# A change to a kernel

A Trainium2 kernel in Tile for eight cores. Each change is traced through the code before it is run; then its result is given, and at the end why.

## The inputs

From the reference program:

~~~python
kernel_name = 'mk_xattn_seq_d1_seqx_r2_7e8176'
_drawn_inputs = setup_float32
def setup_float32(seed: int=0):
    np.random.seed(seed)
    _w = jnp.asarray
    def _rec_inputs():
        import jax
        import jax.numpy as jnp
        _rk = jax.random.key(0)
        x = -0.000125 + 0.9999 * jax.random.normal(jax.random.fold_in(_rk, 1), (16, 100, 512), jnp.float32)
        _lenS = 100 - jax.random.randint(jax.random.fold_in(_rk, 7), (16,), 0, max(1, 100 // 4) + 1, jnp.int32)
        _lenS2 = 722 - jax.random.randint(jax.random.fold_in(_rk, 8), (16,), 0, max(1, 722 // 4) + 1, jnp.int32)
        _ctx_512P = jax.random.normal(jax.random.fold_in(_rk, 11), (16, 16, 256), jnp.float32)
        _ctx_512c = jax.random.dirichlet(jax.random.fold_in(_rk, 511), 0.3 * jnp.ones((16,), jnp.float32), (16, 722))
        _ctx_512t = jnp.einsum('bsk,bkd->bsd', _ctx_512c, _ctx_512P)
        _ctx_512t = _ctx_512t * jax.lax.rsqrt(jnp.mean(jnp.square(_ctx_512t)) + 1e-12) * 0.953939
        ctx_512 = 0.000227908 + 0.99994 * (_ctx_512t + 0.3 * jax.random.normal(jax.random.fold_in(_rk, 611), (16, 722, 256), jnp.float32))
        return (x, ctx_512)
    x, ctx_512 = _rec_inputs()
    def _L0_xattn_setup():
        import jax, jax.numpy as jnp
        import numpy as np
        B, T, E = (8, 2048, 512)
        M, L = (128, 256)
        EPS = 1e-06
        key = jax.random.key(0)
        ks = jax.random.split(key, 5)
        return {'emb': jax.random.normal(ks[0], (B, T, E), dtype=jnp.float32), 'latent': jax.random.normal(ks[1], (B, M, L), dtype=jnp.float32), 'Wq': jax.random.normal(ks[2], (E, E), dtype=jnp.float32) * (1.0 / np.sqrt(E)), 'bq': jnp.zeros((E,), dtype=jnp.float32), 'Wk': jax.random.normal(ks[3], (L, E), dtype=jnp.float32) * (1.0 / np.sqrt(L)), 'bk': jnp.zeros((E,), dtype=jnp.float32), 'Wv': jax.random.normal(ks[4], (L, E), dtype=jnp.float32) * (1.0 / np.sqrt(L)), 'bv': jnp.zeros((E,), dtype=jnp.float32), 'gamma': jnp.ones((E,), dtype=jnp.float32), 'beta': jnp.zeros((E,), dtype=jnp.float32)}
    _L0_xattn_all = _L0_xattn_setup()
    _L0_xattn_in = {k: v for k, v in _L0_xattn_all.items() if k in ('Wq', 'bq', 'Wk', 'bk', 'Wv', 'bv', 'gamma', 'beta')}
    del _L0_xattn_all
    return {'x': x, 'ctx_512': ctx_512, 'L0_xattn_Wq': _L0_xattn_in['Wq'], 'L0_xattn_bq': _L0_xattn_in['bq'], 'L0_xattn_Wk': _L0_xattn_in['Wk'], 'L0_xattn_bk': _L0_xattn_in['bk'], 'L0_xattn_Wv': _L0_xattn_in['Wv'], 'L0_xattn_bv': _L0_xattn_in['bv'], 'L0_xattn_gamma': _L0_xattn_in['gamma'], 'L0_xattn_beta': _L0_xattn_in['beta']}
def setup_float32(seed=0):
    import zlib
    import numpy as np
    out = dict(_drawn_inputs(seed))
    spreads = {'L0_xattn_bq': (0.0, 0.1),
     'L0_xattn_bk': (0.0, 0.1),
     'L0_xattn_bv': (0.0, 0.1),
     'L0_xattn_gamma': (1.0, 0.2),
     'L0_xattn_beta': (0.0, 0.1)}
    factors = {}
    for name, (base, spread) in spreads.items():
        noise = np.random.default_rng([zlib.crc32(name.encode()), seed]).standard_normal(out[name].shape)
        drawn = base * np.exp(spread * noise) if base else spread * noise
        out[name] = jnp.asarray(drawn.astype(out[name].dtype))
    for name, factor in factors.items():
        out[name] = (out[name] * factor).astype(out[name].dtype)
    return out
def setup_inputs():
    return {k: jnp.asarray(v).astype(jnp.bfloat16) for k, v in setup_float32(0).items()}
~~~

## The kernel

This version passes the check below.

~~~python
import math
from contextlib import ExitStack
import concourse.tile as tile
from concourse import bass, mybir
from concourse.libnrt import PhysicalAddress, logical_to_physical_core_id
from concourse.replica_groups import get_dma_mask_from_physical
FP32 = mybir.dt.float32
BF16 = mybir.dt.bfloat16
AF = mybir.ActivationFunctionType
ALU = mybir.AluOpType
AX = mybir.AxisListType
ET = mybir.EngineType
T, E, L, M, NB = 100, 512, 256, 722, 2
NJ = 6
P = 121
FULL = 120
H = E // 2
SCALE = 1.0 / math.sqrt(E)
EPS = 1e-6
ORDER = """
    xs0:D xT0:P xe0:D xT1:P q01:P xs1:A q00:P wt0:P xe1:D we0:A wt1:P xc0:D xc1:D vs2:D q03:P q02:P
    qo00:D q10:P q11:P qp00:P qo01:D we1:A vc2:G ct000:P ce000:D qp01:P qo10:A ct001:P ce001:D ct010:P
    q13:P qe0:A ct011:P q12:P sc00:P ce010:D ce011:D qp10:P vs1:A vs0:A qo11:D ct100:P mx00:D ct101:P
    ex00:A ce100:D ex01:A ce101:D qp11:P sc01:P vc1:G qe1:D mx01:D ex02:A ct111:P ct110:P ce111:A sc10:P
    ex03:A vc0:G ex04:A ra0:D na0:G ce110:D yr0a:P ex05:A mx10:D rb0:D nb0:D sc11:P sa0:G rc0:D wa0:P
    ex10:A nc0:D mx11:D ex11:A ex12:A wb0:P wc0:P ra1:D eu0:D ws0:P yr0b:P ev0:A yr1a:P ex13:A ex14:A
    yv0a:P yv0b:P ex15:A na1:D rb1:D nb1:D rc1:D sq0a:A sq0b:A se0:D sa1:G yg0a:D wa1:P yg0b:D ln0:A
    wb1:P nc1:G ws1:P wc1:P yr1b:P xp0:A ev1:D eu1:A yv1a:P sq1a:A st0a:D st0b:D yv1b:P sq1b:A se1:D
    yg1a:D ln1:A yg1b:D xp1:A st1a:D st1b:D
"""
FIRST_LOADS = "x wq0 wk bv wq1 bq bk"
CTX_LOADS = "c0A c0B wv c1A c1B"
def input_shard_spec():
    return {
        "x": (("core_a", "core_b", "hbm"), None, None),
        "ctx_512": (("core_a", "core_b", "hbm"), None, None),
    }
def _phys_of(logical):
    return PhysicalAddress.from_phys(logical_to_physical_core_id(logical))
def kernel(tc: tile.TileContext, ins: dict, outs: list) -> None:
    nc = tc.nc
    with ExitStack() as st:
        _body(nc, tc, ins, outs, st)
def _body(nc, tc, ins, outs, st):
    x, ctx = ins["x"], ins["ctx_512"]
    wq, wk, wv = ins["L0_xattn_Wq"], ins["L0_xattn_Wk"], ins["L0_xattn_Wv"]
    bq, bk, bv = ins["L0_xattn_bq"], ins["L0_xattn_bk"], ins["L0_xattn_bv"]
    gamma, beta = ins["L0_xattn_gamma"], ins["L0_xattn_beta"]
    out = outs[0]
    sb = st.enter_context(tc.tile_pool(name="sb", bufs=1))
    banks = {n: st.enter_context(tc.tile_pool(name=n, bufs=1, space=bass.MemoryType.PSUM))
             for n in ("T0", "T1", "T2", "S0", "S1", "Y0", "Y1", "A0")}
    def bank(n, shape, dt=FP32):
        return banks[n].tile(shape, dt, name="t" + n)
    def per_b(shape, dt, name):
        return [sb.tile(shape, dt, name=f"{name}{b}") for b in range(NB)]
    x_all = sb.tile([T, NB, E], BF16, name="x_n")
    x_n = [x_all[:, b, :] for b in range(NB)]
    wq_n = [sb.tile([128, 4, 256], BF16, name=f"wq_n{h}") for h in range(2)]
    wk_n = sb.tile([128, 2, E], BF16, name="wk_n")
    wv_n = sb.tile([128, 3, E], BF16, name="wv_n")
    ctx_n = per_b([128, NJ, L], BF16, "ctx_n")
    bqk = sb.tile([128, 2, 2, 2], BF16, name="bqk")
    gam = sb.tile([T, E], BF16, name="gam")
    bet = sb.tile([T, E], BF16, name="bet")
    ident = sb.tile([128, 128], BF16, name="ident")
    ones = sb.tile([128, 128], BF16, name="ones")
    inv128 = sb.tile([128, 128], BF16, name="inv128")
    junk = {"A": sb.tile([128, E], BF16, name="junk_a"), "D": sb.tile([128, E], BF16, name="junk_d")}
    gath = per_b([T, 8, E], BF16, "gath")
    xT = per_b([128, 4, T], BF16, "xT")
    nms = per_b([T, 1], FP32, "nms")
    x_c = per_b([T, E], BF16, "x_c")
    wkT = [sb.tile([128, 2, 2, 128], BF16, name=f"wkT{h}") for h in range(2)]
    qT = [[sb.tile([128, 2, T], BF16, name=f"qT{b}{h}") for h in range(2)] for b in range(NB)]
    qpT = per_b([128, 3, T], BF16, "qpT")
    cT = [[sb.tile([128, 2, 3, 128], BF16, name=f"cT{b}{h}") for h in range(2)] for b in range(NB)]
    w = per_b([P, NJ, T], BF16, "w")
    wn = per_b([P, NJ, T], BF16, "wn")
    nmx = per_b([P, NJ], FP32, "nmx")
    sm = per_b([P, NJ], FP32, "sm")
    rs = per_b([P, NJ], FP32, "rs")
    w01 = per_b([P, T], FP32, "w01")
    w012 = per_b([P, T], BF16, "w012")
    wcT = per_b([128, 3, T], BF16, "wcT")
    wvs = [sb.tile([128, 1], FP32, name=f"wvs{c}") for c in range(3)]
    wv_c = [sb.tile([128, E], BF16, name=f"wv_c{c}") for c in range(3)]
    ss = per_b([T, 2], FP32, "ss")
    sse = per_b([T, 1], FP32, "sse")
    lnv = per_b([T, 1], FP32, "lnv")
    rstd = per_b([T, 1], FP32, "rstd")
    yg = per_b([T, E], BF16, "yg")
    ps = {}
    first = set()
    coll = st.enter_context(tc.collective(replica_groups=[list(range(8))], shared_outs=[g[:, 1:8, :] for g in gath], sems=8))
    def start(key):
        new = key not in first
        first.add(key)
        return new
    def copy(e, dst, src):
        if e == "A":
            nc.scalar.copy(dst, src)
        else:
            nc.vector.tensor_copy(dst, src)
    def tt_bcast(e, dst, src, col, op):
        n = src.shape
        eng = nc.gpsimd if e == "G" else nc.vector
        eng.tensor_tensor(dst, src, col.to_broadcast(list(n)) if len(n) == 2 else col.unsqueeze(2).to_broadcast(list(n)), op)
    def f_xT(e, b):
        ps["xT", b] = pt = bank(f"T{b}", [128, 4, T], BF16)
        for k in range(4):
            nc.tensor.transpose(pt[:, k, :], x_n[b][:, k * 128:(k + 1) * 128], ident[:T, :T])
    def f_xe(e, b):
        copy(e, xT[b][:], ps["xT", b][:])
    def neg_mean(e, dst, src, p):
        if e == "A":
            nc.scalar.activation(junk[e][:p], src, AF.Copy, scale=-1.0 / E, accum_out=dst)
        else:
            nc.vector.tensor_scalar(junk[e][:p], src, -1.0 / E, None, ALU.mult, ALU.add, accum_out=dst)
    def add_col(e, dst, src, col):
        if e == "G":
            tt_bcast(e, dst, src, col, ALU.add)
        else:
            nc.vector.tensor_scalar(dst, src, col, None, ALU.add)
    def f_xs(e, b):
        neg_mean(e, nms[b][:], x_n[b], T)
    def f_xc(e, b):
        add_col(e, x_c[b][:], x_n[b], nms[b][:])
    def f_q(e, b, c):
        h, i = divmod(c, 2)
        if start(("q", b, h)):
            ps["q", b, h] = bank(("S" if b == 0 else "Y") + str(h), [128, 2, T])
        for k in range(4):
            nc.tensor.matmul(ps["q", b, h][:, i, :], wq_n[h][:, k, i::2], xT[b][:, k, :], start=(k == 0), stop=(k == 3))
    def f_qo(e, b, h):
        src = ps["q", b, h]
        if e == "A":
            for i in range(2):
                nc.scalar.activation(qT[b][h][:, i, :], src[:, i, :], AF.Identity, bias=bqk[:, 0, h, i:i + 1])
        else:
            tt_bcast(e, qT[b][h][:], src[:], bqk[:, 0, h, :], ALU.add)
    def f_wt(e, h):
        ps["wt", h] = pt = bank("T2" if h == 0 else "T0", [128, 2, 2, 128], BF16)
        for i in range(2):
            for l in range(2):
                nc.tensor.transpose(pt[:, i, l, :], wk_n[:, l, 256 * h + i:256 * (h + 1):2], ident[:])
    def f_we(e, h):
        copy(e, wkT[h][:], ps["wt", h][:])
    def f_qp(e, b, h):
        if h == 0:
            ps["qp", b] = bank("A0", [128, 3, T])
        pq = ps["qp", b]
        for i in range(2):
            for l in range(2):
                nc.tensor.matmul(pq[:, l, :], wkT[h][:, i, l, :], qT[b][h][:, i, :],
                                 start=(h == 0 and i == 0 and l == 0), stop=False)
            nc.tensor.matmul(pq[:, 2, :], bqk[:, 1, h, i:i + 1].to_broadcast([128, 128]), qT[b][h][:, i, :],
                             start=False, stop=(h == 1 and i == 1))
    def f_qe(e, b):
        if e == "A":
            nc.scalar.mul(qpT[b][:], ps["qp", b][:], SCALE)
        else:
            nc.vector.tensor_scalar(qpT[b][:], ps["qp", b][:], SCALE, None, ALU.mult)
    CT_BANK = {(0, 0, 0): "T1", (0, 0, 1): "T2", (0, 1, 0): "T0", (0, 1, 1): "T1",
               (1, 0, 0): "T2", (1, 0, 1): "T0", (1, 1, 0): "T1", (1, 1, 1): "T2"}
    def f_ct(e, b, h, l):
        ps["ct", b, h, l] = pt = bank(CT_BANK[b, h, l], [128, 3, 122], BF16)
        for i in range(3):
            nc.tensor.transpose(pt[:, i, :P], ctx_n[b][:P, 3 * h + i, l * 128:(l + 1) * 128], ident[:P, :P])
    def f_ce(e, b, h, l):
        copy(e, cT[b][h][:, l, :, :P], ps["ct", b, h, l][:, :, :P])
    def f_sc(e, b, h):
        ps["sc", b, h] = sc = bank(("S" if b == 0 else "Y") + str(h), [128, 3, T])
        for l in range(2):
            for i in range(3):
                nc.tensor.matmul(sc[:, i, :], cT[b][h][:, l, i, :], qpT[b][:, l, :], start=(i == 0 and l == 0), stop=False)
        nc.tensor.matmul(sc[:], inv128[:], qpT[b][:, 2, :].unsqueeze(1).to_broadcast([128, 3, T]), start=False, stop=True)
    def f_mx(e, b, h):
        nc.vector.tensor_reduce(nmx[b][:, 3 * h:3 * h + 3], ps["sc", b, h][:P], AX.X, ALU.max, negate=True)
    def f_ex(e, b, j):
        h, i = divmod(j, 3)
        nc.scalar.activation(w[b][:, j, :], ps["sc", b, h][:P, i, :], AF.Exp, bias=nmx[b][:, j:j + 1],
                             accum_out=sm[b][:, j:j + 1])
    RANGE = {"a": (0, 3), "b": (3, 5), "c": (5, 6)}
    def recip(b, g):
        lo, hi = RANGE[g]
        nc.vector.reciprocal(rs[b][:, lo:hi], sm[b][:, lo:hi])
    def norm(e, b, g):
        lo, hi = RANGE[g]
        if g == "c" and e == "D":
            nc.vector.tensor_scalar(wn[b][:, lo, :], w[b][:, lo, :], rs[b][:, lo:hi], None, ALU.mult)
        else:
            tt_bcast(e, wn[b][:, lo:hi, :], w[b][:, lo:hi, :], rs[b][:, lo:hi], ALU.mult)
    def f_sa(e, b):
        nc.gpsimd.tensor_tensor(w01[b][:], wn[b][:, 0, :], wn[b][:, 1, :], ALU.add)
        nc.gpsimd.tensor_tensor(w012[b][:], w01[b][:], wn[b][:, 2, :], ALU.add)
    left = {(b, l): n for b in range(NB) for l, n in ((0, 4), (1, 12))}
    def acc(b, l, lhs, rhs):
        if start(("wc", b, min(l, 1))):
            if l == 0:
                ps["wc", b, 0] = bank("A0" if b == 0 else "T2", [128, T])
            else:
                ps["wc", b, 1] = bank("T0" if b == 0 else "T1", [128, 2, T])
            s = True
        else:
            s = False
        k = b, min(l, 1)
        left[k] -= 1
        dst = ps["wc", b, 0][:] if l == 0 else ps["wc", b, 1][:, l - 1, :]
        nc.tensor.matmul(dst, lhs, rhs, start=s, stop=(left[k] == 0))
    def wctx(b, g):
        lo, hi = RANGE[g]
        for j in range(lo, hi):
            k = P if j < 2 else FULL
            for l in (1, 2) if g == "a" else (1, 2, 0):
                acc(b, l, ctx_n[b][:k, j, (l - 1) * 128:l * 128] if l else ones[:k, :128], wn[b][:k, j, :])
    def f_ws(e, b):
        acc(b, 0, ones[:P, :128], w012[b][:])
    def f_eu(e, b):
        copy(e, wcT[b][:, 1:3, :], ps["wc", b, 1][:])
    def f_ev(e, b):
        copy(e, wcT[b][:, 0, :], ps["wc", b, 0][:])
    def f_vs(e, c):
        neg_mean(e, wvs[c][:], wv_n[:, c, :], 128)
    def f_vc(e, c):
        add_col(e, wv_c[c][:], wv_n[:, c, :], wvs[c][:])
    def f_yr(e, b, s):
        ps["y", b, s] = bank(("S" if b == 0 else "Y") + str(s), [128, H])
        nc.tensor.matmul(ps["y", b, s][:T], ident[:T, :T], x_c[b][:, s * H:(s + 1) * H], start=True, stop=False)
    def f_yv(e, b, s):
        for l in (1, 2, 0):
            nc.tensor.matmul(ps["y", b, s][:T], wcT[b][:, l, :], wv_c[(2, 0, 1)[l]][:, s * H:(s + 1) * H],
                             start=False, stop=(l == 0))
    def f_sq(e, b, s):
        nc.scalar.activation(junk["A"][:T, :H], ps["y", b, s][:T], AF.Square, scale=1.0 / math.sqrt(E),
                             accum_out=ss[b][:, s:s + 1])
    def f_yg(e, b, s):
        es = slice(s * H, (s + 1) * H)
        nc.vector.tensor_tensor(yg[b][:, es], ps["y", b, s][:T], gam[:, es], ALU.mult)
    def f_se(e, b):
        nc.vector.tensor_scalar(sse[b][:], ss[b][:, 0:1], EPS, None, ALU.add)
    def f_ln(e, b):
        nc.scalar.activation(lnv[b][:], ss[b][:, 1:2], AF.Ln, bias=sse[b][:])
    def f_xp(e, b):
        nc.scalar.activation(rstd[b][:], lnv[b][:], AF.Exp, scale=-0.5)
    def f_st(e, b, s):
        es = slice(s * H, (s + 1) * H)
        nc.vector.scalar_tensor_tensor(gath[b][:, 0, es], yg[b][:, es], rstd[b][:], bet[:, es], ALU.mult, ALU.add)
    steps = {n[2:]: f for n, f in locals().items() if n.startswith("f_")}
    for g in "abc":
        steps["r" + g] = lambda e, b, g=g: recip(b, g)
        steps["n" + g] = lambda e, b, g=g: norm(e, b, g)
        steps["w" + g] = lambda e, b, g=g: wctx(b, g)
    def warm(dst, n):
        nc.tensor.matmul(dst[:, :n * 128].rearrange("p (a b) -> p a b", b=128), ones[:],
                         ones[:].unsqueeze(1).to_broadcast([128, n, 128]), start=True, stop=True)
    with tc.manual_schedule():
        nc.vector.memset(ones[:], 1.0)
        for name in FIRST_LOADS.split():
            if name == "x":
                nc.sync.dma_start(out=x_all[:], in_=x.rearrange("b t e -> t b e"))
            elif name[0] == "x":
                nc.sync.dma_start(out=x_n[int(name[1])], in_=x[int(name[1])])
            elif name == "wk":
                nc.sync.dma_start(out=wk_n[:], in_=wk.rearrange("(c p) f -> p c f", p=128))
            elif name == "bv":
                nc.vector.memset(wv_n[:, 2, :], 0.0)
                nc.sync.dma_start(out=wv_n[0:1, 2, :], in_=bv[:].rearrange("(o f) -> o f", o=1))
            elif name[0] == "b":
                nc.sync.dma_start(out=bqk[:, "qk".index(name[1])],
                                  in_={"bq": bq, "bk": bk}[name][:].rearrange("(h p i) -> p h i", h=2, i=2))
            else:
                h = int(name[2])
                nc.sync.dma_start(out=wq_n[h][:], in_=wq[:, 256 * h:256 * (h + 1)].rearrange("(k p) f -> p k f", p=128))
        nc.scalar.preload_act_table_set("natural_log_exp_and_others")
        nc.gpsimd.memset(ident[:], 0.0)
        nc.gpsimd.affine_select(out=ident[:], in_=ident[:], compare_op=ALU.not_equal, fill=1.0,
                                base=0, pattern=[[-1, 128]], channel_multiplier=1)
        nc.vector.memset(inv128[:], 1.0 / 128)
        for b in range(NB):
            nc.vector.memset(ctx_n[b][96:128, 2:NJ, :], 0.0)
        for name in CTX_LOADS.split():
            if name == "wv":
                nc.sync.dma_start(out=wv_n[:, 0:2, :], in_=wv.rearrange("(c p) f -> p c f", p=128))
            else:
                b, lo = int(name[1]), 0 if name[2] == "A" else 3
                nc.sync.dma_start(out=ctx_n[b][0:FULL, lo:lo + 3, :],
                                  in_=ctx[b, 0:FULL * NJ, :].rearrange("(p j) l -> p j l", j=NJ)[:, lo:lo + 3, :])
        for b in range(NB):
            nc.gpsimd.dma_start(out=ctx_n[b][FULL:P, 0:2, :],
                                in_=ctx[b, FULL * NJ:M, :].rearrange("(p j) l -> p j l", p=1))
        nc.sync.dma_start(out=gam[:], in_=gamma[:].partition_broadcast(T))
        nc.sync.dma_start(out=bet[:], in_=beta[:].partition_broadcast(T))
        for b in range(NB):
            for h in range(2):
                nc.gpsimd.memset(cT[b][h][:, :, :, P:], 0.0)
        wu = bank("Y0", [128, 512])
        for _ in range(5):
            warm(wu, 4)
        for step in ORDER.split():
            name, e = step.split(":")
            k = 1 if name[1].isdigit() else 2
            steps[name[:k]](e, *[int(c) if c.isdigit() else "ab".index(c) for c in name[k:]])
    out_v = out[:, :, :].rearrange("(r b) t e -> b t r e", b=NB)
    pieces = [(0, slice(0, H)), (0, slice(H, E)), (1, slice(0, H)), (1, slice(H, E))]
    for arm in tc.SwitchCoreId([ET.Pool, ET.SP], n=128):
        rank = arm.logical % 8
        pa = [_phys_of(arm.logical - rank + r) for r in range(8)]
        if rank == 0:
            coll.wait_entry_barrier(synchronizes=[])
            n = [bin(get_dma_mask_from_physical(p.phys, arm.pa.phys)).count("1") for p in pa]
            for i, (b, es) in enumerate(pieces):
                if i % 2 == 0:
                    nc.sync.dma_start(out=out_v[b, :, 0, :], in_=gath[b][:, 0, :])
                for g in range(2):
                    lo, hi = (1, 4) if g == 0 else (4, 8)
                    coll.wait_inc(coll.sems[2 * i + g], sum(n[lo:hi]), acquire=[gath[b][:, lo:hi, es]])
                    nc.sync.dma_start(out=out_v[b, :, lo:hi, es], in_=gath[b][:, lo:hi, es])
        else:
            g = 0 if rank < 4 else 1
            for i, (b, es) in enumerate(pieces):
                coll.remote_dma(gath[b][:, rank, es], gath[b][:, 0, es], remote_sem=coll.sems[2 * i + g],
                                pid=pa[0].pnc, routing_id=pa[0].rid,
                                dma_engine_mask=get_dma_mask_from_physical(arm.pa.phys, pa[0].phys))
~~~

## The check

Each version is built for the chip and then run in the instruction-level simulator with its race detector on. The run must end, and the outputs must be finite and agree with the reference within bounds. A version can fail by a data race, a semaphore race, a deadlock, NaN or inf, wrong values, a read of memory that it has not written, or a refusal by the build. The simulator fills memory that was never written with NaN and refuses most reads of bytes that still belong to an earlier tile. Tile gives a tile its slot at its first write; tiles of one tag take their slots in the order in which the code first writes them, while other ready work may be reordered; a deadlock over slots is found when the kernel is built.

## Change 1, to the kernel above

~~~diff
--- before.py
+++ after.py
@@ -18,15 +18,17 @@
 SCALE = 1.0 / math.sqrt(E)
 EPS = 1e-6
 ORDER = """
-    xs0:D xT0:P xe0:D xT1:P q01:P xs1:A q00:P wt0:P xe1:D we0:A wt1:P xc0:D xc1:D vs2:D q03:P q02:P
-    qo00:D q10:P q11:P qp00:P qo01:D we1:A vc2:G ct000:P ce000:D qp01:P qo10:A ct001:P ce001:D ct010:P
-    q13:P qe0:A ct011:P q12:P sc00:P ce010:D ce011:D qp10:P vs1:A vs0:A qo11:D ct100:P mx00:D ct101:P
-    ex00:A ce100:D ex01:A ce101:D qp11:P sc01:P vc1:G qe1:D mx01:D ex02:A ct111:P ct110:P ce111:A sc10:P
-    ex03:A vc0:G ex04:A ra0:D na0:G ce110:D yr0a:P ex05:A mx10:D rb0:D nb0:D sc11:P sa0:G rc0:D wa0:P
-    ex10:A nc0:D mx11:D ex11:A ex12:A wb0:P wc0:P ra1:D eu0:D ws0:P yr0b:P ev0:A yr1a:P ex13:A ex14:A
-    yv0a:P yv0b:P ex15:A na1:D rb1:D nb1:D rc1:D sq0a:A sq0b:A se0:D sa1:G yg0a:D wa1:P yg0b:D ln0:A
-    wb1:P nc1:G ws1:P wc1:P yr1b:P xp0:A ev1:D eu1:A yv1a:P sq1a:A st0a:D st0b:D yv1b:P sq1b:A se1:D
-    yg1a:D ln1:A yg1b:D xp1:A st1a:D st1b:D
+    xs1:D xT0:P xT1:P xe0:D xc1:G q01:P xe1:D q00:P wt0:P vs2:D wt1:P xs0:A q03:P we1:A q02:P vc2:D
+    we0:D q11:P q10:P qo00:D qo01:D qp00:P ct000:P qp01:P ct001:P ct010:P qo10:D q12:P qe0:A ce000:D
+    xc0:G ce001:D vs0:D ce010:A q13:P ct011:P sc00:P vc0:G vs1:A qp10:P ct100:P qo11:D mx00:D ct101:P
+    qp11:P ce011:A ex00:A ce100:D sc01:P ex01:A vc1:G ct111:P ex02:A ce111:A ce101:D ct110:P qe1:D
+    mx01:D ex03:A ra0:D sc10:P ce110:D ex04:A mx10:D ex05:A rb0:D yr0a:P nb0:D rc0:D na0:G yr0c:P nc0:D
+    sc11:P ex10:A wa0:P mx11:D ex11:A yr0d:P wb0:P ex12:A sa0:G wc0:P eu0:A ra1:D ws0:P ev0:D yr1a:P
+    ex13:A ew0:D na1:D yv0c1:P yv0c2:P yv0a2:P yv0c0:P ex14:A yv0a0:P rb1:D ex15:A yv0a1:P sq0c:D
+    yv0d0:P yr1c:P rc1:D yv0d1:P yg0c:D nb1:G sq0a:A yv0d2:P se0:D nc1:D sa1:G wa1:P sq0d:A yg0d:D wb1:P
+    ln0:A wc1:P xp0:A yr1d:P ev1:A eu1:A ws1:P ew1:A yv1c2:P yv1a2:P yv1c1:P yv1a1:P yv1c0:P yv1a0:P
+    yv1d2:P yv1d0:P sq1a:A yg0a:D yv1d1:P st0a:D st0b:D sq1c:D se1:D sq1d:A ln1:A yg1a:D yg1c:D yg1d:D
+    xp1:A st1a:D st1b:D
 """
 FIRST_LOADS = "x wq0 wk bv wq1 bq bk"
 CTX_LOADS = "c0A c0B wv c1A c1B"
@@ -82,10 +84,10 @@
     rs = per_b([P, NJ], FP32, "rs")
     w01 = per_b([P, T], FP32, "w01")
     w012 = per_b([P, T], BF16, "w012")
-    wcT = per_b([128, 3, T], BF16, "wcT")
+    wcT = [[sb.tile([128, T], BF16, name=f"wcT{b}{l}") for l in range(3)] for b in range(NB)]
     wvs = [sb.tile([128, 1], FP32, name=f"wvs{c}") for c in range(3)]
     wv_c = [sb.tile([128, E], BF16, name=f"wv_c{c}") for c in range(3)]
-    ss = per_b([T, 2], FP32, "ss")
+    ss = [{s: sb.tile([T, 1], FP32, name=f"ss{b}{s}") for s in (0, 2, 3)} for b in range(NB)]
     sse = per_b([T, 1], FP32, "sse")
     lnv = per_b([T, 1], FP32, "lnv")
     rstd = per_b([T, 1], FP32, "rstd")
@@ -198,7 +200,7 @@
     def acc(b, l, lhs, rhs):
         if start(("wc", b, min(l, 1))):
             if l == 0:
-                ps["wc", b, 0] = bank("A0" if b == 0 else "T2", [128, T])
+                ps["wc", b, 0] = bank("A0", [128, T])
             else:
                 ps["wc", b, 1] = bank("T0" if b == 0 else "T1", [128, 2, T])
             s = True
@@ -217,30 +219,38 @@
     def f_ws(e, b):
         acc(b, 0, ones[:P, :128], w012[b][:])
     def f_eu(e, b):
-        copy(e, wcT[b][:, 1:3, :], ps["wc", b, 1][:])
+        copy(e, wcT[b][0][:], ps["wc", b, 1][:, 0, :])
     def f_ev(e, b):
-        copy(e, wcT[b][:, 0, :], ps["wc", b, 0][:])
+        copy(e, wcT[b][1][:], ps["wc", b, 1][:, 1, :])
+    def f_ew(e, b):
+        copy(e, wcT[b][2][:], ps["wc", b, 0][:])
     def f_vs(e, c):
         neg_mean(e, wvs[c][:], wv_n[:, c, :], 128)
     def f_vc(e, c):
         add_col(e, wv_c[c][:], wv_n[:, c, :], wvs[c][:])
+    PART = {0: slice(0, H), 2: slice(H, H + 128), 3: slice(H + 128, E)}
+    Y_BANK = {(0, 0): "S0", (0, 2): "T2", (0, 3): "S1", (1, 0): "Y0", (1, 2): "T0", (1, 3): "Y1"}
     def f_yr(e, b, s):
-        ps["y", b, s] = bank(("S" if b == 0 else "Y") + str(s), [128, H])
-        nc.tensor.matmul(ps["y", b, s][:T], ident[:T, :T], x_c[b][:, s * H:(s + 1) * H], start=True, stop=False)
-    def f_yv(e, b, s):
-        for l in (1, 2, 0):
-            nc.tensor.matmul(ps["y", b, s][:T], wcT[b][:, l, :], wv_c[(2, 0, 1)[l]][:, s * H:(s + 1) * H],
-                             start=False, stop=(l == 0))
+        ps["y", b, s] = y = bank(Y_BANK[b, s], [128, PART[s].stop - PART[s].start])
+        left["y", b, s] = 3
+        nc.tensor.matmul(y[:T], ident[:T, :T], x_c[b][:, PART[s]], start=True, stop=False)
+    def f_yv(e, b, s, l):
+        left["y", b, s] -= 1
+        nc.tensor.matmul(ps["y", b, s][:T], wcT[b][l - 1][:], wv_c[l - 1][:, PART[s]],
+                         start=False, stop=(left["y", b, s] == 0))
     def f_sq(e, b, s):
-        nc.scalar.activation(junk["A"][:T, :H], ps["y", b, s][:T], AF.Square, scale=1.0 / math.sqrt(E),
-                             accum_out=ss[b][:, s:s + 1])
+        y, n = ps["y", b, s][:T], PART[s].stop - PART[s].start
+        dst = ss[b][s][:]
+        if e == "A":
+            nc.scalar.activation(junk[e][:T, :n], y, AF.Square, scale=1.0 / math.sqrt(E), accum_out=dst)
+        else:
+            nc.vector.scalar_tensor_tensor(junk[e][:T, :n], y, 1.0 / E, y, ALU.mult, ALU.mult, accum_out=dst)
     def f_yg(e, b, s):
-        es = slice(s * H, (s + 1) * H)
-        nc.vector.tensor_tensor(yg[b][:, es], ps["y", b, s][:T], gam[:, es], ALU.mult)
+        nc.vector.tensor_tensor(yg[b][:, PART[s]], ps["y", b, s][:T], gam[:, PART[s]], ALU.mult)
     def f_se(e, b):
-        nc.vector.tensor_scalar(sse[b][:], ss[b][:, 0:1], EPS, None, ALU.add)
+        nc.vector.tensor_scalar(sse[b][:], ss[b][0][:], EPS, ss[b][2][:], ALU.add, ALU.add)
     def f_ln(e, b):
-        nc.scalar.activation(lnv[b][:], ss[b][:, 1:2], AF.Ln, bias=sse[b][:])
+        nc.scalar.activation(lnv[b][:], ss[b][3][:], AF.Ln, bias=sse[b][:])
     def f_xp(e, b):
         nc.scalar.activation(rstd[b][:], lnv[b][:], AF.Exp, scale=-0.5)
     def f_st(e, b, s):
@@ -300,7 +310,7 @@
         for step in ORDER.split():
             name, e = step.split(":")
             k = 1 if name[1].isdigit() else 2
-            steps[name[:k]](e, *[int(c) if c.isdigit() else "ab".index(c) for c in name[k:]])
+            steps[name[:k]](e, *[int(c) if c.isdigit() else "abcd".index(c) for c in name[k:]])
     out_v = out[:, :, :].rearrange("(r b) t e -> b t r e", b=NB)
     pieces = [(0, slice(0, H)), (0, slice(H, E)), (1, slice(0, H)), (1, slice(H, E))]
     for arm in tc.SwitchCoreId([ET.Pool, ET.SP], n=128):
~~~

### Trace

1. Hunks in order.
 - ORDER: a new issue order. `yr`/`sq`/`yg` now use letters a, c, d, and `yv` has one step per (b, s, l). New steps are `ew0`, `ew1`, `sq0c:D` and `sq1c:D`.
 - `wcT`: one tile per b becomes three [128, T] tiles. `ss`: one [T, 2] tile becomes three [T, 1] tiles keyed 0, 2, 3.
 - `acc`: the l = 0 tile for b = 1 moves from T2 to A0.
 - `f_eu`, `f_ev`, `f_ew`: three copies, one per `wcT` tile.
 - `PART`, `Y_BANK`: y is split into 256 + 128 + 128 columns, in banks S0/T2/S1 and Y0/T0/Y1.
 - `f_yr`, `f_yv`: per part, with a countdown in `left`.
 - `f_sq`: gains a Vector branch.
 - `f_se`, `f_ln`: read the new `ss` tiles.
 - The parser's alphabet becomes "abcd".

2. Parser. `yv0c1`: name[1] is "v", so k = 2 and the arguments are 0, 2, 1. `sq0d` gives (0, 3). `st0b` gives s = 1, and `f_st` still slices by H, so it reads columns 256 to 511. Those are the yg parts c and d. `yg0c` and `yg0d` both precede `st0b`; `yg1c` and `yg1d` precede `st1b`. `yg0a` and `yg1a` precede the matching `st..a`. Every byte has a writer first.

3. Index wrap in `f_yv`: `wcT[b][l - 1]`, `wv_c[l - 1]`. l = 1 gives tile 0 with `wv_c[0]`, l = 2 gives tile 1 with `wv_c[1]`, and l = 0 gives index -1, so tile 2 with `wv_c[2]`. The old code paired l = 1, 2, 0 with `wv_c` 0, 1, 2. `f_eu` fills tile 0 from the first half of the two-part tile, `f_ev` tile 1 from the second, and `f_ew` tile 2 from the l = 0 tile. The pairing is unchanged.

4. Does each y group get its three products? b = 0: c has 1, 2, 0; a has 2, 0, 1; d has 0, 1, 2. b = 1: c has 2, 1, 0; a has 2, 1, 0; d has 2, 0, 1. The counter runs 3 to 0 and stop falls on the last of each. Each `yr` has start=True and is alone in its bank, so no second group clears its bits.

5. Can a one-slot bank deadlock? Each tile is followed along ORDER.
 - T0: xT0, xe0; wt1, we1; ct010, ce010; ct101, ce101; wa0, then eu0 and ev0; yr1c comes after both.
 - T1: xT1, xe1; ct000, ce000; ct011, ce011; ct110, ce110; wa1.
 - T2: wt0, we0; ct001, ce001; ct100, ce100; ct111, ce111; yr0c.
 - A0: qp0, qe0; qp1, qe1; wb0 to ws0, then ew0; wb1 follows ew0.
 - S0: q00/q01, qo00; sc00, mx00, ex00 to ex02; yr0a. S1: qo01, sc01, ex05, then yr0d.
 - Y0: warm-up, q10/q11, qo10, sc10, ex12, yr1a. Y1: qo11, sc11, ex15, yr1d.
 Every successor's first write stands after the last reader of its predecessor, so the code order itself is a valid serial order. No cycle follows.

6. Is any producer now behind its consumer? qp00 follows we0 and qo00; qp01 follows we1 and qo01. sc00 follows ce000, ce001 and qe0; sc01 follows ce010 and ce011; sc10 follows ce100, ce101 and qe1; sc11 follows ce110 and ce111. ra0 follows ex02, rb0 follows ex04, rc0 follows ex05. rb1 follows ex14 and rc1 follows ex15. sa0 follows na0, and sa1 follows na1. xc1 follows xs1; xc0 follows xs0; vc0, vc1 and vc2 follow their vs steps. ew0 follows ws0, and ew1 follows ws1. No read precedes its write.

7. Bank conflict: `eu0:A` and `ev0:D` read T0 from ScalarE and VectorE, and `sq0d:A` and `yg0d:D` both read S1. The Trainium skill's PSUM page says even two readers of a bank and quadrant collide. Here both accesses name one pool tile, and Tile serialises same-bank accesses by two engines within a tensor. This closes.

8. Pool operands. xc1:G, xc0:G, vc0:G, vc1:G, na0:G, nb1:G and the sa steps read and write SBUF tiles only. GpSimd never meets PSUM. The new Vector `eu`/`ev`/`ew` copies take one PSUM source each.

9. `f_se`: `tensor_scalar(sse, ss[b][0], EPS, ss[b][2], ALU.add, ALU.add)` takes one fp32 [T, 1] input, an immediate and an fp32 [T, 1] pointer. sq0a and sq0c precede se0; sq1a and sq1c precede se1. `f_ln` adds the third part, and sq0d and sq1d precede ln0 and ln1. The sum of three parts over E, plus EPS, is what the variance needs, provided each part is right.

10. `f_sq` with e = "D": `nc.vector.scalar_tensor_tensor(junk[e][:T, :n], y, 1.0 / E, y, ALU.mult, ALU.mult, accum_out=dst)`, where `y = ps["y", b, s][:T]`. For sq0c, y is the T2 bank tile, [100, 128] fp32; for sq1c it is the T0 tile. Both tensor inputs, in0 and in1, are therefore in PSUM. Is that legal? The PSUM page of the Trainium skill states that a VectorE instruction may take at most one tensor input from PSUM, and that the chip reads a second one as zeros without an error. The 1.0 / E is an immediate, so neither tensor is a pointer scalar, and the exempted MATCH_VALUE_LOAD pairs are not used. That both operands name the same bytes is not an exemption.

11. Consequence if nothing refused it: the product is y/E × 0, so `ss[b][2]` is 0. The variance loses columns 256 to 383, about a quarter of its mass, and `rstd` grows by about 1/sqrt(0.75), or 15%, on every row of both batches. The outputs would stay finite and be plainly off. The old `f_sq` used ScalarE's Square with one PSUM input, so this operand form is new.

12. Weighing: order, slots, indices and accumulation close. The fault is the two-PSUM-input instruction in `sq0c:D` and `sq1c:D`, present on every schedule. An operand rule of this kind would be met first when the instruction is built or checked, before any value exists. Should the build let it through, wrong values are the next candidate, or a pass where the second read is modelled in full. The printed lines do not show the builder's check, so a refusal is the leading forecast, not a certainty.

Verdict before the run: the build refuses it (chance of passing: 15 in 100).

### Result

The version was refused by the build.

~~~text
AssertionError: scalar_tensor_tensor: in0 and in1 cannot both be in PSUM; an instruction reads at most one non-scalar input from PSUM (copy one to SBUF first)
~~~

## Trying a fix

Step 10 found this fault: the message's `in0` and `in1` are the two `y` operands of `scalar_tensor_tensor` in `f_sq`, the T2 tile for `sq0c:D` and the T0 tile for `sq1c:D`. A Vector copy to SBUF supplies the missing operand; no other printed instruction pairs PSUM inputs.

~~~diff
--- before.py
+++ after.py
@@ -89,4 +89,5 @@
     wv_c = [sb.tile([128, E], BF16, name=f"wv_c{c}") for c in range(3)]
     ss = [{s: sb.tile([T, 1], FP32, name=f"ss{b}{s}") for s in (0, 2, 3)} for b in range(NB)]
+    y_f = per_b([T, 128], FP32, "y_f")
     sse = per_b([T, 1], FP32, "sse")
     lnv = per_b([T, 1], FP32, "lnv")
@@ -245,5 +246,6 @@
             nc.scalar.activation(junk[e][:T, :n], y, AF.Square, scale=1.0 / math.sqrt(E), accum_out=dst)
         else:
-            nc.vector.scalar_tensor_tensor(junk[e][:T, :n], y, 1.0 / E, y, ALU.mult, ALU.mult, accum_out=dst)
+            nc.vector.tensor_copy(y_f[b][:, :n], y)
+            nc.vector.scalar_tensor_tensor(junk[e][:T, :n], y_f[b][:, :n], 1.0 / E, y_f[b][:, :n], ALU.mult, ALU.mult, accum_out=dst)
     def f_yg(e, b, s):
         nc.vector.tensor_tensor(yg[b][:, PART[s]], ps["y", b, s][:T], gam[:, PART[s]], ALU.mult)
~~~

The copy has one PSUM input, and the product has two fp32 SBUF inputs that start on partition 0, so the refusal goes. The sum of squares keeps its fp32 inputs. Two [100, 128] fp32 tiles add 1 KiB per partition, and Tile orders the copy before its reader. What remains is a fault that the refusal hid, such as how `accum_out` accumulates in this instruction or the form of `f_se`; the traced order and slots make that the smaller part. Chance of passing: 85 in 100.

The patched version passed the check.

The patched version passed, so the copy cures the fault for the check: the product now reads two SBUF tensors, and `sq0c:D` and `sq1c:D` stay on VectorE as the change set out. It gives up the single instruction, since each of these steps gains a VectorE copy. The run bears out `accum_out` and `f_se` only within the bounds of the comparison. The patched version was not run on a chip.

## Why change 1 failed

The deciding rule is a limit on operands: a VectorE instruction may take one tensor input from PSUM, and an immediate scalar does not count towards it. It is stated by the PSUM page of the Trainium skill and enforced by the build. The kernel before the change was safe because its `f_sq` always used ScalarE's `AF.Square`, which names the PSUM tile once.

On a chip. The build refuses this version, so no program exists and nothing reaches a chip.

The trace in hindsight. Steps 10 and 12 decided it: the first found the operand pair, and the second put the build's refusal ahead of wrong values while admitting that the builder's check was not printed, a guess that the message settles. Step 8 is false in a detail: "The new Vector `eu`/`ev`/`ew` copies". `ORDER` has `eu0:A` and `eu1:A`, so no `eu` runs on Vector; only `ev0:D` and `ew0:D` do, and each has one PSUM source. The patched version keeps the order, banks and indices of the change, so its pass agrees, within the check, with the closings of steps 2 to 7 and 9. The zero-read arithmetic of step 11 was never run.

To carry over. When a VectorE instruction takes two tensor inputs, as when a square on matmul output moves to it from ScalarE's Square, check the memory of both: at most one may be in PSUM, even when both are the same tile. Pointer scalars do not count.
